# A change to a kernel

A Trainium2 kernel in raw Bass. Each change is traced through the code before it is run; then its result is given, and at the end why.

## The inputs

From the reference program:

~~~python
kernel_name = 'mk_decoder_postln_d1_seqx_r8_0e14db'
~~~

The reference program's inputs, by name, type and shape:

~~~text
x: float32 [32, 56, 128]
ctx_1024: float32 [32, 1500, 128]
L0_attn_w_attn: float32 [128, 384]
L0_attn_b_attn: float32 [384]
L0_attn_w_proj: float32 [128, 128]
L0_attn_b_proj: float32 [128]
L0_xattn_wq: float32 [128, 128]
L0_xattn_wk: float32 [128, 128]
L0_xattn_wv: float32 [128, 128]
L0_xattn_wo: float32 [128, 128]
L0_xattn_rel_bias: float32 [32, 16]
L0_ffn_w1_w: float32 [512, 128]
L0_ffn_w1_s: float32 [512]
L0_ffn_w2_w: float32 [512, 128]
L0_ffn_w2_s: float32 [512]
L0_ffn_h1_w: float32 [512, 512]
L0_ffn_h1_s: float32 [512]
L0_ffn_h2_w: float32 [512, 512]
L0_ffn_h2_s: float32 [512]
L0_ffn_w3_w: float32 [128, 512]
L0_ffn_w3_s: float32 [128]
~~~

## The kernel

This version passes the check below. Parts that the changes do not touch are left out, as marked.

~~~python
from contextlib import ExitStack
import numpy as np
import concourse.bass as bass
from concourse import mybir
F32 = mybir.dt.float32
BF16 = mybir.dt.bfloat16
ALU = mybir.AluOpType
ACT = mybir.ActivationFunctionType
AX = mybir.AxisListType
B, T, C, S = 32, 56, 128, 1500
H, DH = 16, 8
HID = 512
P = 128
EPS = 1e-5
TOK = B * T
GB = 8
NG = B // GB
# ... lines 18 to 30 left out
ST = -(-S // P)
CH = 500
NCH = S // CH
BOUND = (0, S - 2 * 512, S - 512, S)
# ... lines 35 to 42 left out
A_COLS, B_COLS = 3 * T, 2 * T
PIECES = 5
# ... lines 45 to 53 left out
def stack_k(sp, d, m, u, signal):
    r = u % RING
    for slot, i in enumerate(KPART):
        sp.dma_start(m.kst[stack_rows(slot), r, :, :],
                     m.kparts[r, i, :, :].rearrange("(l p) s -> l p s", p=PAIRS)).then_inc(signal, 16)
def stack_q(sp, d, m, n, u, signal, slots=range(SLOTS)):
    for slot in slots:
        i = QPART[slot]
        sp.dma_start(m.qst[stack_rows(slot), u % RING, :, :].rearrange("l p c -> l (p c)"),
                     m.qparts[i, bass.ds(n, 1), :, :].rearrange("n l c -> (n l) c")).then_inc(signal, 16)
def max_scores(nc, m, dst, r, c, p):
    lo, hi = BOUND[c], BOUND[c + 1]
    return nc.tensor.matmul(dst[0:TT, 0:hi - lo], m.qst[0:M_ROW, r, p, :], m.kst[0:M_ROW, r, p, lo:hi],
                            start=True, stop=True)
def reduce_scores(nc, m, src, r, c, p):
    if c == 0:
        return nc.vector.tensor_tensor_reduce(
            out=m.near_out[:, p % 2, :], in0=src[0:TT, 0:FIRST_CH], in1=m.near_nat[:, p, :],
            scale=1.0, scalar=LOWEST, op0=ALU.add, op1=ALU.max, accum_out=m.cmax[:, r, 0, p:p + 1])
    return nc.vector.tensor_reduce(m.cmax[:, r, c, p:p + 1], src[0:TT, 0:BOUND[c + 1] - BOUND[c]], AX.X, ALU.max)
def self_attention_block(nc, d, m):
    with ExitStack() as ctx:
        sem = lambda n: ctx.enter_context(nc.semaphore("sa_" + n))
        sb = lambda n, sh, dt=F32: ctx.enter_context(nc.sbuf_tensor(n, sh, dt))
        xt = m.xh[:, 0, :]
        qt = m.xh[:, 1, :].rearrange("p (g n) -> p g n", g=NG)
        kt, at = (sb(n, [C, NG, GT]) for n in ("kt", "at"))
        qrest = sb("qrest", [C, GT])
        res = m.x1[:, :, :].rearrange("p (g i) c -> p g i c", g=NG)
        wqkv, wproj, wq = sb("wqkv", [C, 3 * C]), sb("wproj", [C, C]), sb("wq", [C, C])
        bqk, bv, bproj, mask = sb("bqk", [C, 2]), sb("bv", [T, C]), sb("bproj", [TT, C]), sb("mask", [T, T])
        v = sb("v", [T, NG, GB, C])
        sc = sb("sc", [T, NG, GB, T])
        x1t = qt
        pt = at[0:T, :, :]
        smx, ssum, srec = sb("smx", [T, NG, GB]), sb("ssum", [T, NG, GB]), sb("srec", [T, NG, GB])
        stats, mv = sb("stats", [TT, NG, NTG, 6]), sb("mv", [TT, NG, NTG, 2])
        sd, rstd = sb("sd", [TT, NG, NTG]), sb("rstd", [TT, NG, NTG])
        qpart = sb("qpart", [C, 3, TOK], BF16)
        eps = sb("eps", [TT, 1])
        rel, onehot, u_sb = sb("rel", [32, H]), sb("onehot", [32, URANGE]), sb("u_sb", [H, URANGE])
        ones = sb("ones", [LANES - 1, S // 2], BF16)
        flat = m.vals[:, :, :, :].rearrange("p a b c -> p (a b c)")
        ctxt, k_left = [flat[:, i * S:(i + 1) * S] for i in range(2)], flat[:, 2 * S:3 * S]
        wk, kpart = sb("wk0", [C, C]), sb("kpart0", [C, 3, S], BF16)
        ps = ctx.enter_context(nc.psum_tensor("sa_ps", [P, 8, 512], F32))
        s_in, s_ld, s_xn = sem("in"), sem("ld"), sem("xn")
        s_q, s_k, s_v, s_qe, s_ke, s_ve = (sem(n) for n in ("q", "k", "v", "qe", "ke", "ve"))
        s_s, s_sm, s_sub, s_e, s_p = (sem(n) for n in ("s", "sm", "sub", "e", "p"))
        s_pt, s_pte, s_o, s_oe, s_y, s_ye = (sem(n) for n in ("pt", "pte", "o", "oe", "y", "ye"))
        s_var, s_sd, s_x1, s_x1t, s_x1e = (sem(n) for n in ("var", "sd", "x1", "x1t", "x1e"))
        s_qx, s_q1, s_qr, s_q3, s_ch, s_xb = (sem(n) for n in ("qx", "q1", "qr", "q3", "ch", "xb"))
        s_ql = [sem(f"ql{n}") for n in range(RING)]
        s_ur, s_u, s_ue, s_ud, s_un, s_nt, s_nte = (sem(n) for n in ("ur", "u", "ue", "ud", "un", "nt", "nte"))
        s_kz, s_mem, s_qz = (sem(n) for n in ("kz", "mem", "qz"))
        s_cx = [sem(f"cx{n}") for n in range(RING)]
        s_wk, s_kp, s_kf, s_kr, s_kw = (sem(n) for n in ("wk", "kp", "kf", "kr", "kw"))
# ... lines 111 to 113 left out
        def schedule(stages):
            number = {"pt": 2, "x1": 4, 6: 5}
            for tau in range(NG + 5):
                yield tau, "start"
                for st in stages:
                    if 0 <= tau - number.get(st, st) < NG:
                        yield tau - number.get(st, st), st
        NIN, NLD = 16 * 4, 16 * 5
        @block.sync
        def _(sp):
# ... lines 124 to 130 left out
            sp.dma_start(bv[:, :], d["b_v"].broadcast_to([T, C])).then_inc(s_in, 16)
            for dst, src in ((wproj, d["w_proj"]), (wq, d["wq"]), (mask, d["mask"]), (m.ident, d["ident"])):
                sp.dma_start(dst[:, :], src).then_inc(s_ld, 16)
            sp.dma_start(bproj[:, :], d["b_proj"].broadcast_to([TT, C])).then_inc(s_ld, 16)
            sp.dma_start(m.x1[:, :, :], d["x"].rearrange("(i p) c -> p i c", p=TT)).then_inc(s_xn, 16)
            sp.wait_ge(s_ue, 1)
            sp.dma_start(d["skew"], u_sb[:, :].unsqueeze(1).broadcast_to([H, T, URANGE])).then_inc(s_ud, 16)
            sp.dma_start(ctxt[1], d["ctxT"][C:2 * C, :]).then_inc(s_cx[1], 16)
            sp.wait_ge(s_mem, 3)
            zeros = m.qst[:, :, :, :].rearrange("k r p c -> k (r p c)").unsqueeze(1)
            spread = m.qparts.rearrange("i (h n) l c -> (i h n l c)", h=4).rearrange(
                "(k b z) -> k b z", k=P, z=RING * PAIRS * TT)
            sp.dma_start(spread, zeros.broadcast_to([P, 4, RING * PAIRS * TT])).then_inc(s_qz, 16)
            for rows, count in ((stack_rows(SLOTS, 0, LANES - 1), LANES - 1), (slice(M_ROW, AUG), AUG - M_ROW)):
                sp.dma_start(m.kst[rows, :, :, :].rearrange("k r p (a s) -> k (r p a) s", a=2),
                             ones[0:count, :].unsqueeze(1).broadcast_to([count, 2 * RING * PAIRS, S // 2])
# ... lines 147 to 152 left out
            def first_k(n):
                sp.wait_ge(s_kr, 3 * n + 3)
# ... lines 155 to 183 left out
        def _(pool):
# ... lines 185 to 188 left out
            for n in range(RING):
                pool.wait_ge(s_kf, 3 * n + 3)
                nc.gpsimd.tensor_tensor(kpart[:, 1, :], k_left, kpart[:, 0, :], ALU.subtract).then_inc(s_kr, 1)
                pool.wait_ge(s_kr, 3 * n + 1)
                nc.gpsimd.tensor_tensor(k_left, k_left, kpart[:, 0, :], ALU.subtract).then_inc(s_kr, 1)
                pool.wait_ge(s_kr, 3 * n + 2)
                nc.gpsimd.tensor_tensor(kpart[:, 2, :], k_left, kpart[:, 1, :], ALU.subtract).then_inc(s_kr, 1)
                if n == 0:
                    pool.wait_ge(s_ld, NLD)
                    pool.wait_ge(s_xn, 16)
                    nc.gpsimd.tensor_tensor(m.x1[:, :, :], m.x1[:, :, :],
                                            bproj[:, :].unsqueeze(1).broadcast_to([TT, NG * NTG, C]),
                                            ALU.add).then_inc(s_xb, 1)
                    pool.wait_ge(s_xb, 2)
            pool.wait_ge(s_kr, 3 * RING)
            nc.gpsimd.memset(m.vals[:, :, :, :], 1.0).then_inc(s_mem, 1)
        @block.tensor
        def _(pe):
# ... lines 207 to 209 left out
            for g, st in schedule((5, 0, 1, 3, 2, 4, 6)):
                if st == "start" and g in K_AT:
                    n = K_AT[g]
                    pe.wait_ge(s_cx[n], 16)
                    if K_BANK[n] == 2:
                        pe.wait_ge(s_ve, NG)
                    for c in range(NCH):
                        if n and c == 0:
                            pe.wait_ge(s_kf, 3 * n)
                        if c == 2:
                            pe.wait_ge(s_kf, 3 * n + 1)
                        nc.tensor.matmul(ps[:, K_BANK[n] + c % 2, 0:CH], wk[:, :], ctxt[n % 2][:, c * CH:(c + 1) * CH],
                                         start=True, stop=True).then_inc(s_kp, 1)
                if (g, st) == (0, "start"):
                    pe.wait_ge(s_in, NIN)
                if (g, st) == (1, "start"):
                    pe.wait_ge(s_ld, NLD)
                if st == "start" and g in NEAR_AT:
                    i = NEAR_AT[g]
                    pe.wait_ge(s_un, 32)
                    pe.wait_ge(s_kf, 3 * RING)
# ... lines 231 to 237 left out
                    mm.then_inc(s_nt, 1)
                if st == 0:
                    if g:
                        pe.wait_ge(s_qe, g)
                        pe.wait_ge(s_ke, g)
                        pe.wait_ge(s_ve, g)
# ... lines 244 to 251 left out
                if st == 1:
# ... lines 253 to 260 left out
                if st == 2:
# ... lines 262 to 269 left out
                if st == 3:
                    pe.wait_ge(s_pte, g + 1)
                    pe.wait_ge(s_ve, g + 1)
                    if g:
                        pe.wait_ge(s_oe, g)
                    else:
                        pe.wait_ge(s_kf, 3)
# ... lines 277 to 280 left out
                if st == 4:
# ... lines 282 to 288 left out
                if st == 5:
# ... lines 290 to 296 left out
                if st == 6:
# ... lines 298 to 311 left out
        def _(act):
            for g, st in schedule((5, 0, 3, 1, 4, 6)):
                if st == "start" and g in K_AT:
                    n = K_AT[g]
                    if n:
                        act.wait_ge(s_kw, 48 * n)
                        act.wait_ge(s_kr, 3 * n)
                    for c in range(NCH):
                        act.wait_ge(s_kp, 3 * n + c + 1)
                        cols, src = slice(c * CH, (c + 1) * CH), ps[:, K_BANK[n] + c % 2, 0:CH]
                        nc.scalar.copy(kpart[:, 0, cols], src)
                        nc.scalar.copy(k_left[:, cols], src).then_inc(s_kf, 1)
                if (g, st) == (0, "start"):
                    act.wait_ge(s_in, NIN)
                if st == 0:
                    act.wait_ge(s_q, g + 1)
                    nc.scalar.activation(qt[:, g, :], ps[:, 0, 0:GT], ACT.Identity, bias=bqk[:, 0:1]).then_inc(s_qe, 1)
                if st == 1:
                    act.wait_ge(s_sub, g + 1)
                    nc.scalar.activation(sc[:, g, :, :], sc[:, g, :, :], ACT.Exp).then_inc(s_e, 1)
                if st == 3:
                    act.wait_ge(s_o, g + 1)
                    nc.scalar.copy(at[:, g, :], ps[:, 6, 0:GT]).then_inc(s_oe, 1)
                if st == 4:
# ... lines 336 to 338 left out
                if st == 5:
                    act.wait_ge(s_x1t, g + 1)
                    nc.scalar.copy(x1t[:, g, :], ps[:, 1, 0:GT]).then_inc(s_x1e, 1)
                if st == 6:
                    act.wait_ge(s_qx, g + 1)
                    nc.scalar.copy(qpart[:, 0, g * GT:(g + 1) * GT], ps[:, 0, 0:GT]).then_inc(s_q1, 1)
        @block.vector
        def _(dve):
# ... lines 347 to 354 left out
            for g, st in schedule((2, 0, 1, "pt", 4, "x1", 6)):
                if (g, st) == (1, "start"):
                    dve.wait_ge(s_ld, NLD)
                if st == "start" and g in NEAR_AT:
                    i = NEAR_AT[g]
                    cols = slice(i * 4 * TT, (i + 1) * 4 * TT)
                    dve.wait_ge(s_nt, i + 1)
                    nc.vector.tensor_copy(m.near_t0[:, cols], ps[:, 2, 0:4 * TT]).then_inc(s_nte, 1)
                    nc.vector.tensor_copy(m.near_t1[:, cols], ps[0:NEAR - P, 3, 0:4 * TT]).then_inc(s_nte, 1)
                if st == "start":
                    continue
                scg = sc[:, g, :, :]
                bc = lambda a: a[:, g, :].unsqueeze(2).broadcast_to([T, GB, T])
                if st == 0:
                    dve.wait_ge(s_k, g + 1)
                    nc.vector.tensor_scalar(kt[:, g, :], ps[:, 1, 0:GT], bqk[:, 1:2], None, ALU.add).then_inc(s_ke, 1)
                    dve.wait_ge(s_v, g + 1)
                    nc.vector.tensor_tensor(v[:, g, :, :], ps[0:T, 2:4, :].rearrange("p a (b c) -> p (a b) c", b=4),
                                            bv[:, :].unsqueeze(1).broadcast_to([T, GB, C]), ALU.add).then_inc(s_ve, 1)
                if st == 1:
                    dve.wait_ge(s_s, g + 1)
                    nc.vector.scalar_tensor_tensor(
                        out=scg, in0=ps[0:T, 4, 0:GT].rearrange("p (b s) -> p b s", b=GB), scalar=float(C) ** -0.5,
                        in1=mask[:, :].unsqueeze(1).broadcast_to([T, GB, T]), op0=ALU.mult, op1=ALU.add).then_inc(s_sm, 1)
                    dve.wait_ge(s_sm, g + 1)
                    link(nc.vector.tensor_reduce(smx[:, g, :], scg, AX.X, ALU.max))
                    nc.vector.tensor_tensor(scg, scg, bc(smx), ALU.subtract).then_inc(s_sub, 1)
                if st == 2:
                    dve.wait_ge(s_e, g + 1)
                    link(nc.vector.tensor_reduce(ssum[:, g, :], scg, AX.X, ALU.add))
                    link(nc.vector.reciprocal(srec[:, g, :], ssum[:, g, :]))
                    nc.vector.tensor_tensor(scg, scg, bc(srec), ALU.mult).then_inc(s_p, 1)
                if st == "pt":
                    dve.wait_ge(s_pt, g + 1)
                    nc.vector.tensor_copy(pt[:, g, :], ps[0:T, 5, 0:GT]).then_inc(s_pte, 1)
                if st == 4:
                    dve.wait_ge(s_y, g + 1)
                    dve.wait_ge(s_xb, 2)
                    nc.vector.tensor_tensor(res[:, g, :, :].rearrange("p i c -> p (i c)"), ps[0:TT, 7, :],
                                            res[:, g, :, :].rearrange("p i c -> p (i c)"),
                                            ALU.add).then_inc(s_ye, 1)
# ... lines 396 to 399 left out
                    for i in range(NTG):
                        ins = nc.vector.bn_aggr(mv[:, g, i, :], stats[:, g, i, :])
                    ins.then_inc(s_var, 1)
                if st == "x1":
                    dve.wait_ge(s_sd, g + 1)
                    link(nc.vector.reciprocal(rstd[:, g, :], sd[:, g, :]))
                    for i in range(NTG):
                        ins = nc.vector.tensor_scalar(m.x1[:, g * NTG + i, :], res[:, g, i, :], mv[:, g, i, 0:1],
                                                      rstd[:, g, i:i + 1], ALU.subtract, ALU.mult)
                    ins.then_inc(s_x1, 1)
                if st == 6:
                    q = lambda i: qpart[:, i, g * GT:(g + 1) * GT]
                    dve.wait_ge(s_q1, g + 1)
                    if g:
                        dve.wait_ge(s_q3, g)
                    nc.vector.tensor_tensor(qrest[:, :], ps[:, 0, 0:GT], q(0), ALU.subtract).then_inc(s_qr, 1)
                    dve.wait_ge(s_qr, g + 1)
                    link(nc.vector.tensor_copy(q(1), qrest[:, :]))
                    nc.vector.tensor_tensor(q(2), qrest[:, :], q(1), ALU.subtract).then_inc(s_q3, 1)
            for n in range(HEAD_START):
                dve.wait_ge(m.s_mx, n + 1)
                reduce_scores(nc, m, ps[:, 4 + n % 2, :], 0, n // PAIRS, n % PAIRS).then_inc(m.s_mr, 1)
def cross_attention_block(nc, d, m):
    with ExitStack() as ctx:
# ... lines 424 to 437 stand in the diff
        misc = ctx.enter_context(nc.psum_tensor("misc", [P, 512], F32))
        s_w, s_own = sem("w"), sem("own")
        s_ctx = [sem(f"ctx{r}") for r in range(RING)]
# ... lines 441 to 449 stand in the diff
            return BODY * g + u
        def run(iteration):
            def whole(eng):
                for b in range(FIRST, B + 1):
                    iteration(0, b)
            return whole
        def filled(g, n, ring, step):
            return BODY // ring * step * g + step * (n // ring + 1)
        def later(g, n):
            return not isinstance(g, int) or RING <= n < B
        def wait(eng, s, v):
            if not isinstance(v, int) or v > 0:
                eng.wait_ge(s, v)
        def live(g, n):
            return not isinstance(g, int) or 0 <= n < B
        FIRST = -1
# ... lines 466 to 474 stand in the diff
                if live(g, u + lag):
                    yield lag, n, n // PAIRS, n % PAIRS
        def misc_user(g, u, j):
            user = MISC.get(j)
            return user if user and (later if user[0] == "k" else live)(g, u + user[2]) else None
        def misc_free(pe, g, u, j):
            for back in range(1, 4 * ST):
                uu, jj = u + (j - back) // ST, (j - back) % ST
                user = misc_user(g, uu, jj)
                if user:
                    kind, part, lag = user
                    n = batch(g, uu + lag)
                    if kind == "k":
                        pe.wait_ge(s_kf, 3 * (n - RING) + part + 1)
# ... lines 489 to 495 stand in the diff
            def scores(g, u, j):
                if j == 0:
                    pe.wait_ge(s_md[u % 2], filled(g, u, 2, 48))
                wait(pe, s_ex, batch(g, u) * ST + j - 1)
                K = st_rows(j)
                for p in range(PAIRS):
                    mm = nc.tensor.matmul(st_ps[0:K, j % 2, p // 4, (p % 4) * TT:(p % 4 + 1) * TT],
                                          m.kst[0:AUG, u % RING, p, j * P:j * P + K],
                                          m.qst[0:AUG, u % RING, p, :],
                                          start=True, stop=True)
                mm.then_inc(s_st, 1)
            def max_chunk(g, u, item):
                lag, n, c, p = item
                r = (u + lag) % RING
                if n == 0:
                    if later(g, u + lag):
                        pe.wait_ge(s_q[r], filled(g, u + lag - RING, RING, Q_LOAD))
                    pe.wait_ge(m.s_kl[r], filled(g, u + lag, RING, 96))
                wait(pe, s_mr, batch(g, u + lag) * CHUNKS + n - 1)
                max_scores(nc, m, max_ps[:, n % 2, :], r, c, p).then_inc(s_mx, 1)
            def value_pair(g, u, t):
                n = batch(g, u)
                wait(pe, s_ex, n * ST + t + 2)
                if t == 0:
                    wait(pe, s_xr, n)
                    wait(pe, s_ve, 3 * n + 3)
                for j in (t, t + 1):
                    K = st_rows(j)
                    for q in range(4):
                        nc.tensor.matmul(pv_ps[32 * q:32 * q + 32, 0:A_COLS],
                                         m.vals[0:K, u % 2, j, 32 * q:32 * q + 32],
                                         e_sb[0:K, j % E_RING, q * A_COLS:(q + 1) * A_COLS],
                                         start=(j == 0), stop=(j == ST - 1), skip_group_check=True)
                for j in (t, t + 1):
                    K = st_rows(j)
                    for i in range(2):
                        q = i + 2 * (j % 2)
                        off = 4 * A_COLS + i * B_COLS
                        mm = nc.tensor.matmul(pv_ps[32 * q:32 * q + 32, A_COLS:A_COLS + B_COLS],
                                              m.vals[0:K, u % 2, j, 32 * (4 + i):32 * (5 + i)],
                                              e_sb[0:K, j % E_RING, off:off + B_COLS],
                                              start=False, stop=(j >= ST - 2), skip_group_check=True)
                mm.then_inc(s_pv, 1)
            def iteration(g, u):
                for j in range(ST):
                    if live(g, u):
                        scores(g, u, j)
                    chunks = list(max_items(g, u, j))
                    if chunks:
                        max_chunk(g, u, chunks[0])
                    pv = (g, u - 1, ST - 2) if j == 1 else (g, u, j - 3)
                    if j % 2 and live(g, pv[1]):
                        value_pair(*pv)
                    if chunks:
                        max_chunk(g, u, chunks[1])
                    user = misc_user(g, u, j)
                    if not user:
# ... lines 553 to 559 stand in the diff
                        pe.wait_ge(s_ctx[r], filled(g, u + lag, RING, 16))
                    if kind == "k":
                        nc.tensor.matmul(misc[:, 0:CH], wk[:, :], ctxt[:, r, part * CH:(part + 1) * CH],
                                         start=True, stop=True).then_inc(s_kp, 1)
                    if kind == "v":
                        for i in range(4):
                            t = 4 * part + i
                            mm = nc.tensor.matmul(misc[0:st_rows(t), i * C:(i + 1) * C],
# ... lines 568 to 578 stand in the diff
            run(iteration)(pe)
        @block.vector
        def _(dve):
            def iteration(g, u):
                b = batch(g, u)
                for j in range(ST):
                    if j < 2 and live(g, u):
                        dve.wait_ge(s_st, b * ST + j + 1)
                        if j == 0:
                            t, near = st_ps[:, 0, :, 0:HALF], m.near_t0[:, :].rearrange("p (a c) -> p a c", a=2)
                        else:
                            t = st_ps[0:NEAR - P, 1, :, 0:HALF].rearrange("p a (h t) -> p a h t", t=T)
                            t = t[:, :, :, T - NEAR + P:T]
# ... lines 592 to 600 stand in the diff
                    if j == NM and live(g, u + 1):
                        dve.wait_ge(s_mr, (b + 2) * CHUNKS)
                        wait(dve, s_nt, b + 1)
# ... lines 604 to 621 stand in the diff
            def v_copy(n, u, c):
                act.wait_ge(s_vp, 3 * n + c + 1)
                src = misc[:, :].rearrange("p (i n) -> p i n", i=4)
                dst = m.vals[:, u % 2, 4 * c:4 * c + 4, :]
                parts = ((P, 0, 4),) if c < 2 else ((P, 0, 3), (st_rows(ST - 1), 3, 4))
                for K, a, z in parts:
                    nc.scalar.copy(dst[0:K, a:z, 0:128].rearrange("p i (g n) -> p i g n", g=4)[:, :, :, 0:24],
                                   src[0:K, a:z, 0:96].rearrange("p i (g n) -> p i g n", g=4))
                    ins = nc.scalar.copy(
                        dst[0:K, a:z, 128:192].rearrange("p i (g n) -> p i g n", g=2)[:, :, :, 0:16],
                        src[0:K, a:z, 96:128].rearrange("p i (g n) -> p i g n", g=2))
                ins.then_inc(s_ve, 1)
            def iteration(g, u):
                b = batch(g, u)
                for j in range(ST):
                    if live(g, u):
                        w = b * ST + j
                        if j < 2:
                            act.wait_ge(s_nb, 2 * b + j + 1)
                        act.wait_ge(s_st, w + 1)
                        wait(act, s_pv, b * PAIRED + j // 2 - 1)
                        K = st_rows(j)
                        nc.scalar.activation(e_sb[0:K, j % E_RING, :].rearrange("p (a c) -> p a c", a=2),
                                             st_ps[0:K, j % 2, :, 0:HALF], ACT.Exp).then_inc(s_ex, 1)
# ... lines 646 to 651 stand in the diff
                        kind, part, lag = user
                        n = batch(g, u + lag)
                        if kind == "k":
                            act.wait_ge(s_kp, 3 * (n - RING) + part + 1)
                            wait(act, s_k3, 3 * (n - RING - 1) + part + 1)
                            if part == 0:
                                wait(act, s_kw[0], 16 * b)
                            cols = slice(part * CH, (part + 1) * CH)
                            nc.scalar.copy(kpart[:, 0, cols], misc[:, 0:CH])
# ... lines 661 to 669 stand in the diff
                                act.wait_ge(s_md[u % 2], filled(g, u, 2, 48))
                            nc.scalar.copy(nmp[:, 0, :], misc[0:PAIRS, 0:TT])
                            nc.scalar.copy(nm_left[:, :], misc[0:PAIRS, 0:TT]).then_inc(s_nr, 1)
            run(iteration)(act)
        @block.gpsimd
        def _(pool):
            pool.wait_ge(s_own, 16)
            def split_k(g, u, c):
                b = batch(g, u)
                if not later(g, u + 3):
                    return
                cols = slice(c * CH, (c + 1) * CH)
                pool.wait_ge(s_kf, 3 * b + c + 1)
                if c == 0:
                    wait(pool, s_kw[1], 16 * b)
                    wait(pool, s_kw[2], 16 * b)
                nc.gpsimd.tensor_tensor(kpart[:, 1, cols], k_left[:, cols], kpart[:, 0, cols],
                                        ALU.subtract).then_inc(s_kr, 1)
                pool.wait_ge(s_kr, 6 * b + 2 * c + 1)
                nc.gpsimd.tensor_tensor(k_left[:, cols], k_left[:, cols], kpart[:, 0, cols],
                                        ALU.subtract).then_inc(s_kr, 1)
                pool.wait_ge(s_kr, 6 * b + 2 * c + 2)
                nc.gpsimd.tensor_tensor(kpart[:, 2, cols], k_left[:, cols], kpart[:, 1, cols],
                                        ALU.subtract).then_inc(s_k3, 1)
            def iteration(g, u):
# ... lines 695 to 706 stand in the diff
                    pool.wait_ge(s_nr, b + 2)
                    nc.gpsimd.tensor_tensor(nmp[:, 1, :], nm_left[:, :], nmp[:, 0, :],
                                            ALU.subtract).then_inc(s_np, 1)
                    pool.wait_ge(s_np, done + 1)
                    nc.gpsimd.tensor_tensor(nm_left[:, :], nm_left[:, :], nmp[:, 0, :],
                                            ALU.subtract).then_inc(s_np, 1)
                    pool.wait_ge(s_np, done + 2)
                    nc.gpsimd.tensor_tensor(nmp[:, 2, :], nm_left[:, :], nmp[:, 1, :],
                                            ALU.subtract).then_inc(s_np, 1)
                    pool.wait_ge(s_np, done + 3)
                split_k(g, u, 2)
            run(iteration)(pool)
        @block.sync
        def _(sp):
            def load_ctx(n, u):
                sp.dma_start(ctxt[:, u % RING, :], d["ctxT"][bass.ds(n * C, C), :]).then_inc(s_ctx[u % RING], 16)
            def store_k(u, i):
                sp.dma_start(m.kparts[u % RING, i, :, :], kpart[:, i, :]).then_inc(s_kw[i], 16)
            def iteration(g, u):
                b = batch(g, u)
                if later(g, u + 2):
                    sp.wait_ge(s_st, b * ST)
                    stack_q(sp, d, m, b + 2, u + 2, s_q[(u + 2) % RING], (0,))
                    for i in range(3):
# ... lines 731 to 740 stand in the diff
                if live(g, u + 1):
                    sp.wait_ge(s_np, 3 * (b + 2))
                    for i in range(3):
                        sp.dma_start(m.qst[M_ROW + i:M_ROW + i + 1, (u + 1) % RING, :, :],
                                     nmp[:, i, :]).then_inc(s_md[(u + 1) % 2], 16)
                if later(g, u + 3):
                    sp.wait_ge(s_kr, 6 * b + 5)
                    store_k(u + 3, 1)
                    sp.wait_ge(s_k3, 3 * (b + 1))
# ... lines 750 to 757 stand in the diff
                sp.wait_ge(m.s_qd[g], 16 * 6)
# ... lines 759 to 765 stand in the diff
        sem = lambda n: ctx.enter_context(nc.semaphore("ff_" + n))
        sb = lambda n, sh, dt=F32: ctx.enter_context(nc.sbuf_tensor(n, sh, dt))
        w1, w2, w3 = sb("w1", [C, HID]), sb("w2", [C, HID]), sb("w3", [P, KC, C])
        h1, h2 = sb("h1", [P, KC, HID]), sb("h2", [P, KC, HID])
        scales, s3 = sb("scales", [P, 4, KC]), sb("s3", [TT, C])
        res, x2 = sb("f_res", [TT, NG, NTG, C]), sb("x2", [TT, NG, NTG, C])
        stats, mv = sb("f_stats", [TT, NG, NTG, 6]), sb("f_mv", [TT, NG, NTG, 2])
        sd, rstd, eps = sb("f_sd", [TT, NG, NTG]), sb("f_rstd", [TT, NG, NTG]), sb("f_eps", [TT, 1])
        x2t = sb("x2t", [C, NG, GT])
        gate, ha, hb = sb("gate", [P, 2, GT]), sb("ha", [P, KC, NG, GT]), sb("hb", [P, KC, NG, GT])
        y3, out = sb("y3", [TT, 2, NTG, C]), sb("out_sb", [TT, NG, NTG, C])
        ps = ctx.enter_context(nc.psum_tensor("ff_ps", [P, 8, 512], F32))
        s_ld, s_y, s_ye, s_var, s_sd, s_x2, s_t, s_te = (sem(n) for n in ("ld", "y", "ye", "var", "sd", "x2", "t", "te"))
        s_mm, s_g, s_u, s_h1, s_h2, s_y3, s_y3e = (sem(n) for n in ("mm", "g", "u", "h1", "h2", "y3", "y3e"))
        s_out, s_o, s_ch, s_eps = (sem(n) for n in ("out", "o", "ch", "eps"))
        block = ctx.enter_context(nc.Block())
        NLD = 16 * 10
        BANKS = 6
        items = [("in", g, o, w) for g in range(NG) for o in range(KC) for w in range(2)]
        items += [("h1", g, o, 0) for g in range(NG) for o in range(KC)]
        items += [("h2", g, o, 0) for g in range(NG) for o in range(KC)]
        number = {it: n for n, it in enumerate(items)}
        def bank(n):
            return 2 + n % BANKS
        Y_BANK = (0, 7, 6, 5)
        def free(pe, n):
            if n < BANKS and bank(n) in Y_BANK:
                pe.wait_ge(s_ye, Y_BANK.index(bank(n)) + 1)
            if n >= BANKS:
                kind, g, o, w = items[n - BANKS]
                s = {("in", 0): s_g, ("in", 1): s_u, ("h1", 0): s_h1, ("h2", 0): s_h2}[kind, w]
                pe.wait_ge(s, g * KC + o + 1)
        @block.sync
        def _(sp):
# ... lines 800 to 805 left out
            sp.dma_start(s3[:, :], d["s3"].broadcast_to([TT, C])).then_inc(s_ld, 16)
# ... lines 807 to 815 left out
        def _(pe):
            def project(g):
                for i in range(NTG):
                    t0 = g * GT + i * TT
                    for k in range(2):
                        mm = nc.tensor.matmul(ps[0:TT, Y_BANK[g], i * C:(i + 1) * C], m.xh[:, k, t0:t0 + TT],
# ... lines 822 to 830 left out
            def product(n):
                kind, g, o, w = items[n]
                free(pe, n)
                if kind == "in":
# ... lines 835 to 837 left out
                else:
                    weights, src, s = (h1, ha, s_u) if kind == "h1" else (h2, hb, s_h1)
# ... lines 840 to 872 left out
        def _(act):
# ... lines 874 to 877 left out
            def transposed(g):
                act.wait_ge(s_t, g + 1)
                nc.scalar.copy(x2t[:, g, :], ps[:, 1, 0:GT]).then_inc(s_te, 1)
# ... lines 881 to 896 left out
            for kind, row, dst, s in (("h1", 2, hb, s_h1), ("h2", 3, ha, s_h2)):
                for g in range(NG):
                    for o in range(KC):
                        n = number[kind, g, o, 0]
# ... lines 901 to 903 left out
                    if kind == "h2" and g:
# ... lines 905 to 907 left out
        def _(dve):
# ... lines 909 to 913 left out
            def norm(g, dst, done, last=0):
# ... lines 915 to 921 left out
                link(nc.vector.reciprocal(rstd[:, g, :], sd[:, g, :]))
                for i in range(NTG):
                    ins = nc.vector.tensor_scalar(dst[:, g, i, :], res[:, g, i, :], mv[:, g, i, 0:1],
                                                  rstd[:, g, i:i + 1], ALU.subtract, ALU.mult)
                ins.then_inc(done, 1)
            def residual(g):
                dve.wait_ge(s_y, g + 1)
                nc.vector.tensor_tensor(res[:, g, :, :].rearrange("p i c -> p (i c)"), ps[0:TT, Y_BANK[g], :],
                                        m.x1[:, g * NTG:(g + 1) * NTG, :].rearrange("p i c -> p (i c)"),
                                        ALU.add).then_inc(s_ye, 1)
# ... lines 932 to 937 left out
            norm(1, x2, s_x2)
            dve.wait_ge(s_ld, NLD)
            for g in range(NG):
                for o in range(KC):
                    n = number["in", g, o, 1]
                    dve.wait_ge(s_mm, n + 1)
                    dve.wait_ge(s_g, g * KC + o + 1)
                    nc.vector.scalar_tensor_tensor(out=ha[:, o, g, :], in0=ps[:, bank(n), 0:GT],
                                                   scalar=scales[:, 1, o:o + 1], in1=gate[:, o % 2, :],
                                                   op0=ALU.mult, op1=ALU.mult).then_inc(s_u, 1)
                if g + 2 < NG:
                    norm(g + 2, x2, s_x2)
            for g in range(NG):
                dve.wait_ge(s_y3, g + 1)
                nc.vector.tensor_tensor(y3[:, g % 2, :, :], ps[0:TT, g % 2, :].rearrange("p (i c) -> p i c", i=NTG),
                                        s3[:, :].unsqueeze(1).broadcast_to([TT, NTG, C]), ALU.mult).then_inc(s_y3e, 1)
                dve.wait_ge(s_y3e, g + 1)
                link(nc.vector.tensor_tensor(res[:, g, :, :], y3[:, g % 2, :, :], x2[:, g, :, :], ALU.add))
                norm(g, out, s_o, NG)
def build(nc, d):
    with ExitStack() as ctx:
        sb = lambda n, sh, dt=F32: ctx.enter_context(nc.sbuf_tensor(n, sh, dt))
        m = Shared()
        m.qparts = d["qslots"].rearrange("a i c n -> (a i c n)").rearrange(
# ... lines 962 to 967 stand in the diff
        m.s_wo = ctx.enter_context(nc.semaphore("wo_ready"))
        m.wo = sb("wo_sb", [P, 2, C])
        m.ident = sb("ident_sb", [P, P])
        m.x1 = sb("x1", [TT, NG * NTG, C])
        m.xh = sb("xh", [P, 2, TOK])
        with ExitStack() as inner:
            ib = lambda n, sh, dt=F32: inner.enter_context(nc.sbuf_tensor(n, sh, dt))
            m.near_nat = ib("near_nat", [TT, PAIRS, FIRST_CH])
            m.near_t0, m.near_t1 = ib("near_t0", [P, HT]), ib("near_t1", [NEAR - P, HT])
            m.kst, m.qst = ib("kst", [P, RING, PAIRS, S], BF16), ib("qst", [P, RING, PAIRS, TT], BF16)
            m.near_out, m.cmax = ib("near_out", [TT, 2, FIRST_CH], BF16), ib("cmax", [TT, 2, NCH, PAIRS])
            m.vals = ib("vals", [P, 2, ST, 32 * VG])
            self_attention_block(nc, d, m)
            cross_attention_block(nc, d, m)
        ffn_block(nc, d, m)
def _bucket_start():
    return [1, 2, 3, 4, 5, 6, 7, 8, 12, 16, 23, 32, 46, 64, 91]
def _onehot():
    starts = _bucket_start()
    out = np.zeros((32, URANGE), np.float32)
    for u in range(URANGE):
        r = u - (T - 1)
        out[(16 if r > 0 else 0) + sum(abs(r) >= x for x in starts), u] += 1.0
        out[31, u] -= 1.0
    return out
def _selectors():
    out = np.zeros((2, P, P), np.float32)
# ... lines 995 to 999 left out
def _by_pair(w):
    return np.asarray(w).reshape(C, PAIRS, 2, DH).transpose(0, 2, 3, 1).reshape(C, C)
def _wo_rows(wo):
    out = np.zeros((P, 2, C), wo.dtype)
    rows = wo.reshape(H, DH, C)
    for q in range(4):
        for k in range(3):
            out[32 * q + 8 * k:32 * q + 8 * k + 8, 0] = rows[3 * q + k]
        for k in range(2):
            out[32 * q + 8 * k:32 * q + 8 * k + 8, 1] = rows[12 + 2 * (q % 2) + k]
    return out
def _own():
    out = np.zeros((P, PIECES), np.float32)
    for row in range(P):
        for i in range(PIECES):
            out[row, i] = row % 32 // 8 == (i if i < 3 else i - 3)
    return out
def kernel(x, ctx_1024, L0_attn_w_attn, L0_attn_b_attn, L0_attn_w_proj, L0_attn_b_proj, L0_xattn_wq, L0_xattn_wk,
# ... lines 1018 to 1021 left out
    x, ctx = np.asarray(x), np.asarray(ctx_1024)
    flat = x.reshape(TOK, C)
    b_attn = np.asarray(L0_attn_b_attn)
    arrays = {
        "x": flat, "xT": flat.T, "ctxT": ctx.transpose(0, 2, 1).reshape(B * C, S),
        "w_attn": L0_attn_w_attn, "b_qk": b_attn[0:2 * C].reshape(2, C).T, "b_v": b_attn[2 * C:].reshape(1, C),
        "w_proj": L0_attn_w_proj, "b_proj": np.asarray(L0_attn_b_proj).reshape(1, C),
        "mask": np.where(np.tril(np.ones((T, T), bool)), 0.0, MASKED).astype(np.float32),
        "wq": _by_pair(L0_xattn_wq), "wk": _by_pair(L0_xattn_wk), "wv": L0_xattn_wv, "wo": _wo_rows(np.asarray(L0_xattn_wo)),
        "rel_bias": L0_xattn_rel_bias, "onehot": _onehot(), "ident": np.eye(P, dtype=np.float32),
        "sel": _selectors(), "own": _own(),
        "w1": np.asarray(L0_ffn_w1_w).T, "w2": np.asarray(L0_ffn_w2_w).T, "h1": np.asarray(L0_ffn_h1_w).T,
        "h2": np.asarray(L0_ffn_h2_w).T, "w3": np.asarray(L0_ffn_w3_w).T,
        "scales": np.stack([np.asarray(a).reshape(HID // P, P).T
                            for a in (L0_ffn_w1_s, L0_ffn_w2_s, L0_ffn_h1_s, L0_ffn_h2_s)]),
        "s3": np.asarray(L0_ffn_w3_s).reshape(1, C),
# ... lines 1038 to 1040 left out
    for name, a in arrays.items():
        a = np.ascontiguousarray(a)
        ins[f"in_{name}"] = a
        d[name] = nc.dram_tensor(f"in_{name}", a.shape, mybir.dt.from_np(a.dtype), kind="ExternalInput").ap()
    d["out"] = nc.dram_tensor("out", (TOK, C), F32, kind="ExternalOutput").ap()
    d["skew"] = nc.dram_tensor("skew", (H, T, URANGE), F32, kind="Internal").ap()
    d["qslots"] = nc.dram_tensor("qslots", (2, SLOTS, C // 2, TOK), BF16, kind="Internal").ap()
    d["kparts"] = nc.dram_tensor("kparts", (RING, 2, 3, C // 2, S), BF16, kind="Internal").ap()
    build(nc, d)
    r = _run(nc, [ins], core_ids=[0])
    return np.asarray(r.results[0]["out"]).reshape(B, T, C)
~~~

## The check

Each version is built for the chip and then run in the instruction-level simulator with its race detector on. The run must end, and the outputs must be finite and agree with the reference within bounds. A version can fail by a data race, a semaphore race, a deadlock, NaN or inf, wrong values, a read of memory that it has not written, or a refusal by the build. The simulator fills memory that was never written with NaN and refuses most reads of bytes that still belong to an earlier tile. The race detector takes semaphore waits and drains, with what follows from them, as order. Queue order serves between TensorE's matmuls and transposes, except in the row-tile case below; on another engine it does not order a compute instruction's write after an earlier compute instruction's read, whatever the distance. It also counts as data races, when nothing orders them, two engines on one PSUM bank and 32-partition quadrant, reads included; two matmuls from different row tiles of one tiling mode into one bank and quadrant; and two Pool instructions in which different Q7 cores both read or both write the same 16 partitions, the cores being counted from each operand's start partition. A wait on an engine's compute instruction covers its earlier compute instructions. Most reads of SBUF or PSUM bytes last written under another tensor's name are refused, padding included.

## Change 1, to the kernel above

~~~diff
--- before.py
+++ after.py
@@ -424,14 +424,13 @@
         sem = lambda n: ctx.enter_context(nc.semaphore("ca_" + n))
         sb = lambda n, sh, dt=F32: ctx.enter_context(nc.sbuf_tensor(n, sh, dt))
         wk, wv = sb("wk", [C, C]), sb("wv", [C, C])
-        sel = sb("sel", [P, 2, P])
         ctxt = sb("ctxt", [C, RING, S])
         k_left, kpart = sb("k_left", [C, S]), sb("kpart", [C, 3, S], BF16)
         e_sb = sb("e_sb", [P, E_RING, HT])
         nmax = sb("nmax", [TT, PAIRS])
         nmp, nm_left = sb("nmp", [PAIRS, 3, TT], BF16), sb("nm_left", [PAIRS, TT])
-        x_sb, den, rec = sb("x_sb", [P, PIECES * T]), sb("den", [P, PIECES * T]), sb("rec", [P, PIECES * T])
-        own, x_own = sb("own", [P, PIECES]), sb("x_own", [P, PIECES * T])
+        x_sb, x_own, own = sb("x_sb", [P, PIECES * T]), sb("x_own", [P, PIECES, T]), sb("own", [P, PIECES])
+        x_sum, den, rec = sb("x_sum", [P, 2, T]), sb("den", [P, 3, T]), sb("rec", [P, 2, T])
         max_ps = ctx.enter_context(nc.psum_tensor("max_ps", [P, 2, 512], F32))
         st_ps = ctx.enter_context(nc.psum_tensor("st_ps", [P, 2, 2, 512], F32))
         pv_ps = ctx.enter_context(nc.psum_tensor("pv_ps", [P, 512], F32))
@@ -441,9 +440,10 @@
         s_kw, s_q = [sem(f"kw{i}") for i in range(3)], [sem(f"q{r}") for r in range(RING)]
         s_md = [sem(f"md{r}") for r in range(2)]
         s_mx, s_mr = m.s_mx, m.s_mr
-        s_st, s_kp, s_vp, s_nt, s_pv, s_dn = (sem(n) for n in ("st", "kp", "vp", "nt", "pv", "dn"))
-        s_kf, s_ve, s_ex, s_xr, s_nr, s_dr = (sem(n) for n in ("kf", "ve", "ex", "xr", "nr", "dr"))
-        s_kr, s_k3, s_np, s_ro = sem("kr"), sem("k3"), sem("np"), sem("ro")
+        s_st, s_kp, s_vp, s_nt, s_pv = (sem(n) for n in ("st", "kp", "vp", "nt", "pv"))
+        s_kf, s_ve, s_ex, s_xr, s_nr = (sem(n) for n in ("kf", "ve", "ex", "xr", "nr"))
+        s_kr, s_k3, s_np = sem("kr"), sem("k3"), sem("np")
+        s_ds, s_dl, s_xs, s_db = sem("ds"), sem("dl"), sem("xs"), sem("db")
         s_nb, s_nm, s_rc, s_xo, s_xh = (sem(n) for n in ("nb", "nm", "rc", "xo", "xh"))
         block = ctx.enter_context(nc.Block())
         def batch(g, u):
@@ -466,9 +466,8 @@
         M0 = ST - HEAD_START // 2
         CHUNKS = PAIRS * NCH
         PAIRED = ST // 2
-        MISC = {0: ("v", 0, 1), 1: ("v", 1, 1), 2: ("v", 2, 1), 3: ("den", 0, -1),
-                4: ("k", 0, 3), 5: ("k", 1, 3), 6: ("k", 2, 3), M0: ("nmt", 0, 1)}
-        NM, REC_A, REC_B, XH = M0 - 1, 4, 5, 9
+        MISC = {0: ("v", 0, 1), 1: ("v", 1, 1), 2: ("v", 2, 1), 4: ("k", 0, 3), 5: ("k", 1, 3), 6: ("k", 2, 3), M0: ("nmt", 0, 1)}
+        NM, REC, XH = M0 - 1, 7, 9
         def max_items(g, u, j):
             for i in range(2):
                 lag, n = (1, 2 * (j + ST - M0) + i) if j < M0 else (2, 2 * (j - M0) + i)
@@ -489,7 +488,7 @@
                     elif kind == "v":
                         pe.wait_ge(s_ve, 3 * n + part + 1)
                     else:
-                        pe.wait_ge(s_dr if kind == "den" else s_nr, n + 1)
+                        pe.wait_ge(s_nr, n + 1)
                     return
         @block.tensor
         def _(pe):
@@ -553,7 +552,7 @@
                         continue
                     kind, part, lag = user
                     if isinstance(g, int) and u == -1:
-                        pe.wait_ge(s_w, 16 * 4)
+                        pe.wait_ge(s_w, 16 * 2)
                     misc_free(pe, g, u, j)
                     n, r = batch(g, u + lag), (u + lag) % RING
                     if kind in ("k", "v") and part == 0:
@@ -568,11 +567,6 @@
                                                   ctxt[:, r, t * P:t * P + st_rows(t)], wv[:, :],
                                                   start=True, stop=True)
                         mm.then_inc(s_vp, 1)
-                    if kind == "den":
-                        pe.wait_ge(s_xr, n + 1)
-                        nc.tensor.matmul(misc[:, 0:A_COLS], sel[:, 0, :], x_sb[:, 0:A_COLS], start=True, stop=True)
-                        nc.tensor.matmul(misc[:, A_COLS:A_COLS + B_COLS], sel[:, 1, :],
-                                         x_sb[:, A_COLS:A_COLS + B_COLS], start=True, stop=True).then_inc(s_dn, 1)
                     if kind == "nmt":
                         pe.wait_ge(s_nm, n + 1)
                         nc.tensor.transpose(misc[0:PAIRS, 0:TT], nmax[:, :], m.ident[0:TT, 0:TT]).then_inc(s_nt, 1)
@@ -592,9 +586,6 @@
                             near = m.near_t1[:, :].rearrange("p (a h t) -> p a h t", a=2, t=T)
                             near = near[:, :, :, T - NEAR + P:T]
                         nc.vector.tensor_tensor(t, t, near, ALU.add).then_inc(s_nb, 1)
-                    if j == XH and live(g, u - 1):
-                        dve.wait_ge(s_ro, b)
-                        nc.vector.tensor_tensor(x_own[:, :], x_sb[:, :], rec[:, :], ALU.mult).then_inc(s_xo, 1)
                     for lag, n, c, p in max_items(g, u, j):
                         dve.wait_ge(s_mx, (b + lag) * CHUNKS + n + 1)
                         reduce_scores(nc, m, max_ps[:, n % 2, :], (u + lag) % 2, c, p).then_inc(s_mr, 1)
@@ -604,18 +595,14 @@
                         nc.vector.tensor_reduce(nmax[:, :], m.cmax[:, (u + 1) % 2, :, :].rearrange("q c p -> q p c"),
                                                 AX.X, ALU.max, negate=True).then_inc(s_nm, 1)
                     if live(g, u - 1):
-                        if j == REC_A:
-                            dve.wait_ge(s_dr, b)
-                            nc.vector.reciprocal(rec[:, 0:A_COLS], den[:, 0:A_COLS]).then_inc(s_rc, 1)
-                        if j == REC_B:
-                            nc.vector.reciprocal(rec[:, A_COLS:A_COLS + B_COLS],
-                                                 den[:, A_COLS:A_COLS + B_COLS]).then_inc(s_rc, 1)
+                        if j == REC:
+                            dve.wait_ge(s_db, b)
+                            nc.vector.reciprocal(rec[:, :, :], den[:, 0:2, :]).then_inc(s_rc, 1)
                         if j == XH:
-                            dve.wait_ge(s_xo, b)
-                            for i, (lo, hi) in enumerate(((0, A_COLS), (A_COLS, A_COLS + B_COLS))):
-                                nc.vector.tensor_reduce(m.xh[:, i, bass.ds((b - 1) * T, T)],
-                                                        x_own[:, lo:hi].rearrange("p (i t) -> p t i", t=T),
-                                                        AX.X, ALU.add).then_inc(s_xh, 1)
+                            dve.wait_ge(s_rc, b)
+                            dve.wait_ge(s_xs, 2 * b)
+                            nc.vector.tensor_tensor(m.xh[:, :, (b - 1) * T:b * T], x_sum[:, :, :], rec[:, :, :],
+                                                    ALU.mult).then_inc(s_xh, 1)
             run(iteration)(dve)
         @block.scalar
         def _(act):
@@ -646,6 +633,7 @@
                     if j == 1 and live(g, u - 1):
                         act.wait_ge(s_pv, b * PAIRED)
                         wait(act, s_xo, b - 1)
+                        wait(act, s_ds, 32 * (b - 1))
                         nc.scalar.copy(x_sb[:, :], pv_ps[:, 0:PIECES * T]).then_inc(s_xr, 1)
                     user = misc_user(g, u, j)
                     if user:
@@ -661,9 +649,6 @@
                             nc.scalar.copy(k_left[:, cols], misc[:, 0:CH]).then_inc(s_kf, 1)
                         if kind == "v":
                             v_copy(n, u + lag, part)
-                        if kind == "den":
-                            act.wait_ge(s_dn, n + 1)
-                            nc.scalar.copy(den[:, :], misc[:, 0:PIECES * T]).then_inc(s_dr, 1)
                         if kind == "nmt":
                             act.wait_ge(s_nt, n + 1)
                             if live(g, u):
@@ -695,12 +680,20 @@
                 b = batch(g, u)
                 split_k(g, u, 0)
                 if live(g, u - 1):
-                    pool.wait_ge(s_rc, 2 * b)
-                    nc.gpsimd.tensor_tensor(rec[:, :].rearrange("p (i t) -> p i t", t=T),
-                                            rec[:, :].rearrange("p (i t) -> p i t", t=T),
+                    pool.wait_ge(s_xr, b)
+                    nc.gpsimd.tensor_tensor(x_own[:, :, :], x_sb[:, :].rearrange("p (i t) -> p i t", t=T),
                                             own[:, :].unsqueeze(2).broadcast_to([P, PIECES, T]),
-                                            ALU.mult).then_inc(s_ro, 1)
-                    pool.wait_ge(s_ro, b)
+                                            ALU.mult).then_inc(s_xo, 1)
+                    pool.wait_ge(s_xo, b)
+                    wait(pool, s_xh, b - 1)
+                    nc.gpsimd.tensor_tensor(x_sum[:, :, :], x_own[:, 0:4:3, :], x_own[:, 1:5:3, :],
+                                            ALU.add).then_inc(s_xs, 1)
+                    pool.wait_ge(s_xs, 2 * b - 1)
+                    nc.gpsimd.tensor_tensor(x_sum[:, 0, :], x_sum[:, 0, :], x_own[:, 2, :],
+                                            ALU.add).then_inc(s_xs, 1)
+                    pool.wait_ge(s_dl, 80 * b)
+                    nc.gpsimd.tensor_tensor(den[:, 1, :], den[:, 1, :], den[:, 2, :], ALU.add).then_inc(s_db, 1)
+                    pool.wait_ge(s_db, b)
                 split_k(g, u, 1)
                 if live(g, u + 1):
                     done = 3 * (b + 1)
@@ -731,10 +724,27 @@
                         sp.wait_ge(s_kw[i], 16 * b)
                     stack_k(sp, d, m, u + 2, m.s_kl[(u + 2) % RING])
                     stack_q(sp, d, m, b + 2, u + 2, s_q[(u + 2) % RING], range(1, SLOTS))
+                if live(g, u - 1):
+                    sp.wait_ge(s_xr, b)
+                    totals = x_sb[31:P:32, :]
+                    sp.dma_start(m.dens[0, :, :], totals[:, 0:A_COLS + T]).then_inc(s_ds, 16)
+                    sp.dma_start(m.dens[1, :, :].rearrange("q (a c) -> q a c", a=2),
+                                 totals[:, A_COLS:A_COLS + B_COLS].unsqueeze(1).broadcast_to([4, 2, B_COLS])
+                                 ).then_inc(s_ds, 16)
                 if live(g, u + 4):
                     if live(g, u + 1):
                         sp.wait_ge(s_vp, 3 * (b + 2))
                     load_ctx(b + 4, u + 4)
+                if live(g, u - 1):
+                    sp.wait_ge(s_ds, 32 * b)
+                    wait(sp, s_xh, b - 1)
+                    rows = m.dens[0, :, :].rearrange("q (k t) -> (q k) t", t=T).unsqueeze(1)
+                    sp.dma_start(den[:, 0, :], rows.broadcast_to([16, 8, T])).then_inc(s_dl, 16)
+                    for h in range(2):
+                        for i in range(2):
+                            rows = m.dens[1, 2 * i:2 * i + 2, :].rearrange("q (k t) -> (q k) t", t=T).unsqueeze(1)
+                            sp.dma_start(den[64 * h:64 * h + 64, 1 + i, :],
+                                         rows.broadcast_to([8, 8, T])).then_inc(s_dl, 16)
                 if later(g, u + 3):
                     sp.wait_ge(s_kf, 3 * (b + 1))
                     store_k(u + 3, 0)
@@ -750,8 +760,6 @@
                     store_k(u + 3, 2)
             for dst, src in ((wk, d["wk"]), (wv, d["wv"])):
                 sp.dma_start(dst[:, :], src).then_inc(s_w, 16)
-            for i in range(2):
-                sp.dma_start(sel[:, i, :], d["sel"][i]).then_inc(s_w, 16)
             for n in range(RING):
                 load_ctx(n, n)
             for g in range(NG):
@@ -759,7 +767,7 @@
             sp.dma_start(m.wo[:, :, :], d["wo"]).then_inc(m.s_wo, 16)
             sp.dma_start(own[:, :], d["own"]).then_inc(s_own, 16)
             run(iteration)(sp)
-            sp.wait_ge(s_xh, 2 * B)
+            sp.wait_ge(s_xh, B)
 def ffn_block(nc, d, m):
     KC = HID // P
     with ExitStack() as ctx:
@@ -962,6 +970,7 @@
             "(i n l c) -> i n l c", i=3, n=B, l=LANES)
         m.kparts = d["kparts"].rearrange("r a i c s -> (r a i c s)").rearrange(
             "(r i c s) -> r i c s", r=RING, i=3, c=C)
+        m.dens = nc.dram_tensor("dens", (2, 4, A_COLS + T), F32, kind="Internal").ap()
         m.s_qd = [ctx.enter_context(nc.semaphore(f"qd{g}")) for g in range(NG)]
         m.s_kl = [ctx.enter_context(nc.semaphore(f"kl{r}")) for r in range(RING)]
         m.s_mx, m.s_mr = ctx.enter_context(nc.semaphore("mx")), ctx.enter_context(nc.semaphore("mr"))
~~~

### Trace

1. The hunks, in order.
- Buffers: `sel` goes. `x_own` becomes [P,5,T], and `x_sum` [P,2,T], `den` [P,3,T] and `rec` [P,2,T] are set up.
- Semaphores: `s_dn`, `s_dr`, `s_ro` go; `s_ds`, `s_dl`, `s_xs`, `s_db` come.
- `MISC` loses slot 3, and `REC` = 7 replaces REC_A and REC_B.
- `misc_free`: the else branch waits on `s_nr` only.
- PE: the `s_w` wait drops to 32 and the den matmuls go.
- DVE: one reciprocal and one multiply into `m.xh` replace the x_own multiply, two reciprocals and two reduces.
- ACT: the x_sb copy gains a wait on `s_ds`; the den copy goes.
- Pool: mask, two adds into `x_sum`, one add in `den`.
- SP: two stores x_sb to `m.dens`, five loads to `den`, no sel loads, final wait `s_xh` B.
- `build`: DRAM tensor `dens` [2,4,4T].

2. Do the denominators reach the right rows? A group q holds its ones column at row 31, so `x_sb[31:P:32, :]` gives four rows. `dens[0]` takes columns 0..4T. Its view `(q k) t` has 16 rows, each repeated 8 times, so partition 32q+8k+l gets head k of group q. For k=3 it gets the first B total, which is positive. `own` is zero there, so the product is a finite 0.

3. B part: `dens[1]` holds the two B blocks twice, so k=0..3 gives B0,B1,B0,B1. The load for (h,i) puts group 2i+q' on partitions 64h+32q'+8k. Slots 1 and 2 of `den` then hold groups q' and q'+2. `value_pair` uses q = i + 2*(j%2), so that pair is the even/odd split of one head set. The Pool add forms the full total, and each half is divided by it; `_wo_rows` repeats rows by q%2, which adds the halves. The values hold.

4. Sums: `x_own[:, 0:4:3, :]` is pieces 0 and 3, `x_own[:, 1:5:3, :]` is 1 and 4, and piece 2 is then added to slot 0. That matches own's five pieces.

5. Operand legality: compute operands all start at partition 0 with unit partition step, and Pool touches only SBUF. The strided partition source occurs in a DMA only, in dim 0. The `den` loads pair a [128,T] destination with a [16,8,T] source; element counts agree, 7168 each. The existing nmp store already pairs [1,8,TT] with [8,TT], though that differs only by a unit dim. The Trainium skill does not say what the builder compares. Both streams run in the same order.

6. Counts: batch b raises `s_ds` by 32 and `s_dl` by 16+4*16 = 80. Pool waits 80, 160, ..., 2560 and SP waits 32..1024. `s_xs` rises 2 a batch and `s_xh` 1, ending at 32 = B. `s_w` has two loads, 32. All agree.

7. SBUF reuse, batch b against b-1.
- x_sb: ACT waits `s_xo` b-1 and `s_ds` 32(b-1), covering both readers.
- den: SP waits `s_xh` b-1, which follows `s_rc` and `s_db` of b-1.
- x_sum: Pool waits `s_xh` b-1.
- rec: DVE's `s_db` b follows `s_dl` 80b, whose loads followed `s_xh` b-1.
- x_own: Pool's `s_db` wait covers its earlier adds.

8. Can the new chain deadlock? At b=1, SP waits `s_xr` 1, from ACT at j=1. That needs PE's value pair at j=1, fed by the `s_md` DMAs of iteration 0. SP then waits `s_vp` 9, given by v matmuls at j=0..2. Pool's split_k(0) waits for the k copy at j=4. DVE blocks on `s_db` only at j=7, after serving the reductions PE needs to reach j=4. No cycle appears.

9. `misc`: with slot 3 gone, the k matmul at j=4 scans back to v part 2 at j=2 and waits `s_ve`. v at j=0 scans back to nmt and waits `s_nr`. Both name the last reader.

10. What orders the rewriting of `m.dens`? It is a single buffer. The loads of batch b read it; the stores of iteration b+1 overwrite it after only `sp.wait_ge(s_xr, b)` for the new b. ACT's copy before that waits `s_pv`, `s_xo` b-1 and `s_ds`. Pool's `s_xo` comes ahead of its `pool.wait_ge(s_dl, 80 * b)`, so it does not cover the loads.

11. Middle trip, b=10: after the loads SP runs `sp.wait_ge(s_np, 3 * (b + 2))` = 36. Pool raises s_np to 36 in iteration 10, past its waits `s_dl` >= 800 and `s_db` >= 10. The loads have landed before SP leaves iteration 10. The same holds through b=30: live(g,31) is true and `s_np` 96 is waited.

12. Last trips. At u=31, live(g,32) is false because B=32, so the `s_np` wait is skipped; later(g,34) is false too. SP issues the five loads (s_dl to 2480) and meets no further wait in that iteration. At u=32 it meets live(g,31): `sp.wait_ge(s_xr, 32)`, then both stores into `dens`.

13. Does `s_xr` 32 imply `s_dl` 2480 by another route? ACT at u=32, j=1 waits `s_pv` 32*PAIRED, `s_xo` 31 and `s_ds` 992. `s_xo` 31 is Pool's mask in iteration 31, ahead of the 2480 wait. `s_ds` 992 concerns the stores. PE in u=31 waits `s_md`, `s_ex`, `s_xr` and `s_ve`; no misc user is live there, and max items with lag 1 or 2 are not live. DVE gives `s_nb` for u=31 at j=0 and 1, before its REC at j=7. So nothing leads from the loads to that copy.

14. Is the SP queue enough? The Trainium skill's DMA page says in-order starts on one engine's queue secure only an earlier descriptor's reads by a later completion, and that nothing orders DMAs across the 16 engines. The B loads have 8 source rows and the stores 4, so the engine splits differ. A `dens` store can therefore write DRAM that an iteration-31 load may still read. In time the gap is long, about an iteration, yet the detector counts order by semaphores.

15. Weighing: arithmetic, counts and SBUF reuse hold, and no deadlock appears. The one fault is the write of `dens` at u=32 after the reads issued at u=31, left without a wait because the covering `s_np` wait stops with live(g,u+1). It should be reported as a data race in DRAM, late in the run. The doubt left is whether the detector orders DMAs of one queue.

Verdict before the run: it fails with a data race (chance of passing: 36 in 100).

### Result

The version failed with a data race.

~~~text
RaceCondition: Single-core race (core 0)
WRITE(dens) without proper synchronization with prior op READ(dens) that updates ca_dl to 2416, but this WRITE only waited on ca_dl >= 2400. Both are SDMA packets (numbered per (queue, engine) ring, over the whole run, in the order their producers registered them): prior is packets on HWDGE queue of SP (qSPDynamicHW) engines 0,1,2,3,4,5,6,7,8,9,10,11,12,13,14,15 (#870 on engine 0); current is packets on HWDGE queue of SP (qSPDynamicHW) engines 0,1,2,3 (#875 on engine 0): the two DMAs spray these bytes over their engines differently (or the simulator does not know which engine moves which byte  [cut]
Prior Instruction I-15603 :  SP DMACopy wait:S[ca_xh]>=30 out=[dt.float32@den_set:[[168, 128], [1, 1], [1, 56]]] in=[dt.float32@dens_set:[[56, 16], [0, 8], [1, 56]]] queue=qSPDynamicHW mode=Copy oob_is_err=True cce_op=AluOpType.bypass single_packet=False ant_dge_precooked=False  update:S[ca_dl]+=16
Current Instruction I-15609 :  SP DMACopy wait:S[ca_xr]>=32 out=[dt.float32@dens_set:[[224, 4], [1, 224]]] in=[dt.float32@x_sb_set+8680:[[8960, 4], [1, 224]]] queue=qSPDynamicHW mode=Copy oob_is_err=True cce_op=AluOpType.bypass single_packet=False ant_dge_precooked=False  update:S[ca_ds]+=16
~~~

## Trying a fix

Steps 12 to 14 found it: the prior READ is the first `den` load of batch 31 (`ca_dl` 2416 = 2400 + 16), the current WRITE the `dens[0]` store after `ca_xr` >= 32. The message is cut. Before that store SP must wait for all five loads, `ca_dl` 2480.

~~~diff
--- before.py
+++ after.py
@@ -727,4 +727,5 @@
                 if live(g, u - 1):
                     sp.wait_ge(s_xr, b)
+                    wait(sp, s_dl, 80 * (b - 1))
                     totals = x_sb[31:P:32, :]
                     sp.dma_start(m.dens[0, :, :], totals[:, 0:A_COLS + T]).then_inc(s_ds, 16)
~~~

At b = 32 the new wait asks for 80 * 31 = 2480, which all five loads of batch 31 supply, so both stores follow every read of `dens`. At b = 1 the helper skips it. The loads counted are already issued and later ones come behind the wait, so neither deadlock nor semaphore race follows. What remains is the unseen end of iteration 32 and the numerical comparison; steps 2 to 4 support the values. Chance of passing: 89 in 100.

The patched version passed the check.

The pass confirms that ordering the `dens` stores behind the previous batch's loads removes the reported race, and that no second fault the check can see lay behind it; the patched version was not run on a chip. The patch cures the fault. Through b=31 the `s_np` wait already gave that order, so the new wait orders something new only at b=32. The change is kept whole.

## Why change 1 failed

Within one ring a later packet's write comes after an earlier packet's read, but nothing is ordered across engines, as the DMA page of the Trainium skill says. The load is spread over 16 engines and the store over four, so sharing SP's queue does not protect `dens`.

Before the change there was no such buffer: the totals went from `x_sb` through a matmul on `sel` into `misc`, and ACT's copy and `s_dr` ordered its reuse.

On a chip the overwrite is equally unordered, but the store comes about an iteration after the load, so whether it ever reaches unread bytes is unclear and not run.

The trace in hindsight. The verdict before the run was right. Steps 10 to 13 decided it: the covering `s_np` wait is traced through b=30, its loss at u=31 is found, and the other routes through `s_xo`, `s_ds` and DVE are closed.

Step 5 is false in "the `den` loads pair a [128,T] destination with a [16,8,T] source; element counts agree, 7168 each": only the first load does. The four B loads pair 64 partitions with [8,8,T], 3584 each. In step 8 the value pair at j=1 of b=1 belongs to batch 0, which the `s_md` DMAs of iteration -1 feed; those of iteration 0 gate it only because PE runs the first scores of batch 1 ahead of it, so the finding of no cycle stands.

Step 14 argued from the B loads. The named pair is the `dens[0]` load and store, 16 source rows against 4, and the same argument holds. The result settles step 15's doubt for DMAs of one queue that spread over different engines, and the pass of the patched version shows that the build accepts the reshaped pairs of step 5.

To carry over. Where a buffer is rewritten each iteration and its reads are covered only through a wait meant for other work, evaluate that wait's guard in every iteration, the last ones included. The issuing DMA queue does not order a store after earlier loads that spread over other engines.
